# A change to a kernel

A Trainium2 kernel in raw Bass. Each change is traced through the code before it is run; then its result is given, and at the end why.

## The inputs

From the reference program:

~~~python
kernel_name = 'mk_adaln_ffn_d1_seqx_r8_3888e0'
~~~

The reference program's inputs, by name, type and shape:

~~~text
x: float32 [8, 128, 256]
cond_2048: float32 [8, 256]
L0_cond_Wq: float32 [128, 128]
L0_cond_Wk: float32 [128, 128]
L0_cond_Wv: float32 [128, 128]
L0_cond_b: float32 [1]
L0_ffn_w_gate: float32 [1024, 256]
L0_ffn_w_up: float32 [1024, 256]
L0_ffn_w_down: float32 [256, 1024]
L0_ffn_ln_weight: float32 [1024]
~~~

## The kernel

This version passes the check below. Parts that the changes do not touch are left out, as marked.

~~~python
import concourse.bass as bass
from concourse import mybir
from contextlib import ExitStack
B, C, T = 8, 128, 256
NH, DH = 16, 8
I = 1024
P = 128
NHP = NH // 2
QT = T // P
SPLITS = ((0, 0), (0, 1), (0, 2), (1, 0), (1, 1), (2, 0))
SLOTS = 8
MAX_ROWS = slice(5 * SLOTS + 6, 11 * SLOTS, SLOTS)
BIAS_ROWS = slice(5 * SLOTS + 7, 11 * SLOTS, SLOTS)
LOADS = 2 * len(SPLITS) + 2
SCALE = 1.0 / DH ** 0.5
NEG = 1.0e30
EPS = 1e-5
RMS_EPS = 1e-6
QMAX = 127.0
MAGIC = 12582912.0
GROUPS = (0, 1, 3, 5, B)
HEAD_COLS = 2 * (DH + 1)
PAIR_COLS = 2 * HEAD_COLS
BF16_ONES = 1.0019378662109375
LAG = 1
FIRST, LAST = -1, B
QK_SLOTS = {(-1, 3): 3, (-1, 5): 4, (0, 3): 5, (0, 5): 6, (2, 1): 7}
V_SLOTS = {(-1, 1): 1, (-1, 2): 2, (-1, 4): 3, (0, 1): 4, (1, 3): 5, (2, 3): 6, (3, 3): 7}
VALUES_AT = ((4, 5), (6,), (7,), (), (0,), (1,), (2,), (3,))
T_BANKS = 3
INTS_SLOT = (5, 3)
WEIGHT_SUM_SLOTS = {(-1, 2): (0,), (-1, 4): (1,), (-1, 6): (2,), (-1, 7): (3,), (0, 0): (4, 5)}
WEIGHT_TOTAL_SLOT = (1, 1)
EARLY = (("qk", 1), ("v", 0), ("qk", 2))
AHEAD = 3
KNOWN = B - 2
NP_RING = 8
RING = 4
def has(b):
    return 0 <= b < B
def steps(n):
    return range(8 if n < B else 4)
def extra_units(n, k):
    names = []
    if (n, k) in QK_SLOTS:
# ... lines 46 to 61 left out
def unit_numbers():
    order = list(EARLY)
    for n in range(FIRST, LAST + 1):
        for k in steps(n):
            pair = 8 * n + k - LAG
            ongoing = 0 <= pair < 8 * B
            halves = [("t", 2 * pair), ("t", 2 * pair + 1)] if ongoing else []
            if has(n + 1):
                order += halves[:1] + extra_units(n, k) + halves[1:]
# ... lines 71 to 74 left out
def adaln_ffn_kernel(nc, x, cond, wqkT, wvT, att_b, wgT, wuT, wdT, ln_w, out):
    f32 = mybir.dt.float32
    bf16 = mybir.dt.bfloat16
    ALU = mybir.AluOpType
    ACT = mybir.ActivationFunctionType
    AX = mybir.AxisListType
    bias_scr = nc.dram_tensor("bias_scr", (B, 2, 3, T), bf16).ap()
    ctx = ExitStack()
    with ctx:
        def sb(name, shape, dt):
            return ctx.enter_context(nc.sbuf_tensor(name, shape, dt))
        def pb(name, shape, dt):
            return ctx.enter_context(nc.psum_tensor(name, shape, dt))
        def sem(name):
            return ctx.enter_context(nc.semaphore(name))
# ... lines 90 to 100 left out
        ident_f = sb("ident_f", [P, P], f32)
# ... lines 102 to 128 left out
        w_inv = sb("w_inv", [P, 3], f32)
        ln_bc = sb("ln_bc", [P, I], f32)
        g_scale = sb("g_scale", [P, B], f32)
        g_half = sb("g_half", [P, B], f32)
        u_scale = sb("u_scale", [P, B], f32)
        u_sq = sb("u_sq", [P, B], f32)
        silu_g = sb("silu_g", [P, 2, 512], f32)
        hid = sb("hid", [P, 2, 2, 512], f32)
        hid_sq = sb("hid_sq", [P, I], f32)
        h_ssq = sb("h_ssq", [P, B], f32)
        hw = sb("hw", [P, 3, I], f32)
        h_amax = sb("h_amax", [P, B], f32)
        h_ms = sb("h_ms", [P, B], f32)
        half_neg = sb("half_neg", [P, 1], f32)
        h_rs = sb("h_rs", [P, B], f32)
        h_step = sb("h_step", [P, B], f32)
        u_down = sb("u_down", [P, B], f32)
        u_tmp = sb("u_tmp", [P, B], f32)
        u_eps = sb("u_eps", [P, B], f32)
        h_lim = sb("h_lim", [P, B], f32)
        h_qs = sb("h_qs", [P, B], f32)
        h_os = sb("h_os", [P, B], f32)
        h_m = sb("h_m", [P, 2, I], f32)
        h_T = sb("h_T", [P, 2, 8, P], bf16)
        o_sb = sb("o_sb", [P, 2, T], f32)
        s_ps = pb("s_ps", [P, 2, 2, 2, T], f32)
        t_ps = pb("t_ps", [P, T_BANKS, 2, T], f32)
        y_ps = pb("y_ps", [P, 512], f32)
        wqk_in = sem("wqk_in")
        wv_in = sem("wv_in")
        x_in = [sem(f"x_in{r}") for r in range(4)]
        mask_bc_in = [sem(f"mask_bc_in{r}") for r in range(4)]
        w_in = [sem(f"w_in{q}") for q in range(6)]
        ln_in = sem("ln_in")
        mask_in = sem("mask_in")
        bias_stored = sem("bias_stored")
# ... lines 165 to 183 left out
        unit_ready = sem("unit_ready")
        unit_free = [sem(f"unit_free{r}") for r in range(T_BANKS)]
        qk0_ready = sem("qk0_ready")
        q0_copied = sem("q0_copied")
# ... lines 188 to 190 left out
        pv_done = sem("pv_done")
        y_raw_ready = sem("y_raw_ready")
        yn_step = sem("yn_step")
        yq_scale = sem("yq_scale")
        scales_ready = sem("scales_ready")
        gu_ready = sem("gu_ready")
        silu_done = sem("silu_done")
        hid_done = sem("hid_done")
        sq_done = sem("sq_done")
        hw_done = sem("hw_done")
        amax_done = sem("amax_done")
        u_tmp_done = sem("u_tmp_done")
        step_done = sem("step_done")
        os_done = sem("os_done")
        hms_done = sem("hms_done")
        hs_pool = sem("hs_pool")
        gated = sem("gated")
        last_ints_ready = sem("last_ints_ready")
        last_ints_copied = sem("last_ints_copied")
        hm_done = sem("hm_done")
        hT_ready = sem("hT_ready")
        hT_copied = sem("hT_copied")
        down_ready = sem("down_ready")
        o_ready = sem("o_ready")
        unit = unit_numbers()
        def t_bank(u):
            return t_ps[:, u % T_BANKS].rearrange("p e t -> p (e t)")
        down_ps = [y_ps, t_bank(2)]
        def freed(name):
            return unit_free[unit[name] % T_BANKS]
        def wait_taken(engine, name):
            engine.wait_ge(freed(name), unit[name] // T_BANKS + 1)
        def load_part(queue, b, side, part):
            stack = (q_st, k_st)[side][b % RING]
            for slot in range(len(SPLITS)):
                if SPLITS[slot][side] == part:
                    queue.dma_start(stack[slot::SLOTS], parts[:, b % 2, side, part, :]).then_inc(stack_in[b % RING], 16)
        def load_mask(queue, r):
            b0, b1 = GROUPS[r], GROUPS[r + 1]
            queue.dma_start(mask_bc[:, b0:b1, :].rearrange("p b t -> p (b t)"),
                         cond[b0:b1].rearrange("b t -> (b t)").partition_broadcast(P)).then_inc(mask_bc_in[r], 16)
        def load_weights(queue, q):
            m, half = divmod(q, 2)
            n_a = (1, 1, 4)[m]
            src = (wgT, wuT, wdT)[m].rearrange("(h a p) n -> h p a n", p=P, a=n_a)[half]
            queue.dma_start(w_f[:, m, 1024 * half:1024 * half + 1024].rearrange("p (a n) -> p a n", a=n_a), src)\
              .then_inc(w_in[q], 16)
        def slot_number(n, k):
            return 8 * (n - (B - 1)) + k
        block = ctx.enter_context(nc.Block())
        @block.sync
        def _(sp):
            def load_x(r):
                b0, b1 = GROUPS[r], GROUPS[r + 1]
                sp.dma_start(x_sb[:, b0:b1, :], x[b0:b1].rearrange("b c t -> c b t")).then_inc(x_in[r], 16)
            def load_rows(b):
                if b < RING:
                    sp.wait_ge(q_zeroed, b + 1)
                    sp.wait_ge(k_zeroed, b + 1)
                    sp.wait_ge(small_const, 2)
                    sp.dma_start(q_st[b % RING][BIAS_ROWS], ones6[:, :, :].to_broadcast([6, NHP, T]))\
                      .then_inc(stack_in[b % RING], 16)
                else:
                    sp.wait_ge(unit_ready, unit["t", 16 * (b - RING + 1) - 1] + 1)
                    sp.dma_start(q_st[b % RING][MAX_ROWS], zeros6[:, :, :].to_broadcast([6, NHP, T]))\
                      .then_inc(stack_in[b % RING], 16)
            def load_bias(b):
                if b == 0:
                    sp.wait_ge(bias_stored, 16)
                sp.dma_start(k_st[b % RING][BIAS_ROWS],
                             bias_scr[b].rearrange("i k t -> (i k) t").unsqueeze(1).to_broadcast([6, NHP, T]))\
                  .then_inc(stack_in[b % RING], 16)
            def load_high(b, side):
                sp.wait_ge(hi_ready, b + 1)
                load_part(sp, b, side, 0)
            def load_low(b, sides):
                for part in (1, 2):
                    sp.wait_ge(parts_step, 3 * b + 1 + part)
                    for side in sides:
                        load_part(sp, b, side, part)
            def load_max_rows(b, tau):
                g = 2 * b + tau
                wait_taken(sp, ("rows", g))
                sp.dma_start(q_st[b % RING][MAX_ROWS, 4 * tau:4 * tau + 4, :], nm_rows[:, g % 2, :])\
                  .then_inc(nm_in[g % 2], 16)
# ... lines 276 to 288 left out
            for n in range(FIRST, LAST + 1):
# ... lines 290 to 295 left out
                if n == 3:
                    sp.dma_start(ln_bc[:, :], ln_w.partition_broadcast(P)).then_inc(ln_in, 16)
                if has(n + 2):
                    load_high(n + 2, 1)
# ... lines 300 to 314 left out
        def _(pool):
# ... lines 316 to 318 left out
            pool.memset(ident_b[:, :], 0.0).then_inc(ident_ready, 1)
            pool.memset(ident_f[:, :], 0.0).then_inc(ident_ready, 1)
            pool.wait_ge(mask_in, 32)
            pool.tensor_scalar(bias_t[:, 0, :], mask8[:, :], -1.0, NEG / SCALE, ALU.add, ALU.mult).then_inc(bias_step, 1)
            pool.tensor_scalar(bias_t[:, 1, :], mask8[:, :], b8[:, 0:1], 1.0 / SCALE, ALU.mult, ALU.mult)\
                .then_inc(bias_step, 1)
            pool.wait_ge(bias_step, 2)
            pool.tensor_tensor(bias_t[:, 0, :], bias_t[:, 0, :], bias_t[:, 1, :], ALU.add).then_inc(bias_step, 1)
            pool.wait_ge(bias_step, 3)
            pool.tensor_scalar(bias_parts[:, 0, 0, :], bias_t[:, 0, :], 1.0, 1.0, ALU.mult, ALU.mult).then_inc(bias_step, 1)
# ... lines 329 to 341 left out
            def negate_maxes(b, tau):
# ... lines 343 to 347 left out
                if g:
                    pool.wait_ge(unit_ready, unit["rows", g - 1] + 1)
                pool.tensor_scalar(part[0], m, -1.0, 1.0, ALU.mult, ALU.mult).then_inc(nm_step, 1)
                pool.wait_ge(nm_step, 5 * g + 1)
                pool.tensor_tensor(r[0], m, part[0], ALU.add).then_inc(nm_step, 1)
                pool.wait_ge(nm_step, 5 * g + 2)
                pool.tensor_scalar(part[1], r[0], -1.0, 1.0, ALU.mult, ALU.mult).then_inc(nm_step, 1)
                pool.wait_ge(nm_step, 5 * g + 3)
                pool.tensor_tensor(r[1], r[0], part[1], ALU.add).then_inc(nm_step, 1)
                pool.wait_ge(nm_step, 5 * g + 4)
                pool.tensor_scalar(part[2], r[1], -1.0, 1.0, ALU.mult, ALU.mult).then_inc(nm_step, 1)
# ... lines 359 to 376 left out
            def quantize_weights(step):
                m, k = divmod(step, 3)
                if k == 0:
                    pool.wait_ge(wscale_step, 3)
                    pool.wait_ge(abs_done, 6)
                    pool.tensor_scalar(w_f[:, m, :], w_f[:, m, :], w_inv[:, m:m + 1], MAGIC, ALU.mult, ALU.add)\
                        .then_inc(w_rounded, 1)
                elif k == 1:
                    pool.wait_ge(w_rounded, m + 1)
                    pool.tensor_scalar(w_f[:, m, :], w_f[:, m, :], MAGIC + 1.0, MAGIC - 1.0, ALU.min, ALU.max)\
                        .then_inc(w_clipped, 1)
                else:
                    pool.wait_ge(w_clipped, m + 1)
                    pool.tensor_scalar(w_q[:, m, :], w_f[:, m, :], 1.0, -MAGIC, ALU.mult, ALU.add)\
                        .then_inc(w_ready, 1)
            weight_steps = {2: ((), (0,)), 3: ((), (1,)), 4: ((), (2,)), 5: ((3, 4), (5,)), 6: ((6, 7), (8,))}
            split_parts(1)
            for n in range(FIRST, LAST + 1):
                if has(n):
                    negate_maxes(n, 1)
                if has(n + 3):
                    split_parts(n + 3)
                for step in weight_steps.get(n, ((), ()))[0]:
                    quantize_weights(step)
                if has(n + 1):
                    negate_maxes(n + 1, 0)
                for step in weight_steps.get(n, ((), ()))[1]:
                    quantize_weights(step)
            pool.wait_ge(ln_in, 16)
            def weight_hidden(u):
                b, f = divmod(u, 2)
                pool.wait_ge(hid_done, u + 1)
                if b >= 3:
                    pool.wait_ge(hm_done, 2 * b - 4)
                pool.tensor_tensor(hw[:, b % 3, 512 * f:512 * f + 512], hid[:, b % 2, f, :],
                                   ln_bc[:, 512 * f:512 * f + 512], ALU.mult).then_inc(hw_done, 1)
            def hidden_rms(b):
                c = slice(b, b + 1)
                pool.wait_ge(hms_done, b + 1)
                pool.tensor_tensor(h_rs[:, c], h_ms[:, c], half_neg[:, :], ALU.pow).then_inc(hs_pool, 1)
                pool.wait_ge(hs_pool, 2 * b + 1)
                pool.tensor_scalar(h_lim[:, c], h_ms[:, c], h_rs[:, c], u_eps[:, c], ALU.mult, ALU.mult)\
                    .then_inc(hs_pool, 1)
            for b in range(B + 1):
                if b < B:
                    weight_hidden(2 * b)
                if b >= 1:
                    hidden_rms(b - 1)
                if b < B:
                    weight_hidden(2 * b + 1)
        @block.scalar
        def _(act):
            def take(name):
                act.wait_ge(unit_ready, unit[name] + 1)
                return t_bank(unit[name])
            def exponentials(t):
                src = take(("t", t))
                if t >= NP_RING:
                    act.wait_ge(pv_done, (t - NP_RING) // 2 + 1)
                act.activation(probs[:, t % NP_RING].rearrange("p e t -> p (e t)"), src, ACT.Exp, scale=SCALE)\
                   .then_inc(freed(("t", t)), 1)
            def copy_qk(b):
                src = take(("qk", b))
                if b >= 4:
                    act.wait_ge(parts_step, 3 * (b - 4) + 1)
                act.activation(qk_f[:, b % 4].rearrange("p a t -> p (a t)"), src, ACT.Copy)\
                   .then_inc(freed(("qk", b)), 1)
            def place_values(b):
                src = take(("v", b))
                vv = src[:, 0:QT * C].rearrange("p (a s d) -> p a s d", s=2, d=DH)
                dst = v_pad[:, b].rearrange("p k a (s n) -> p (k a) s n", s=2)
                act.activation(dst[:, :, :, 0:DH], vv, ACT.Copy).then_inc(freed(("v", b)), 1)
            def copy_max_rows(g):
                src = take(("rows", g))
                if g >= 2:
                    act.wait_ge(nm_in[g % 2], 16 * (g // 2))
                act.activation(nm_rows[:, g % 2, :], src.bitcast(bf16)[0:24, 0:QT * P], ACT.Copy)\
                   .then_inc(freed(("rows", g)), 1)
            def quantize_y(b):
                act.wait_ge(yq_scale, 3 * b + 3)
                if b:
                    act.wait_ge(unit_ready, unit["ints", b - 1] + 1)
                src = take(("ych", b))
                act.activation(y_m[:, :], src[:, 0:T], ACT.Copy, bias=MAGIC, scale=y_qs[:, b:b + 1])\
                    .then_inc(freed(("ych", b)), 1)
            def copy_y_ints(b):
                src = take(("ints", b))
                act.activation(ffn_x[:, :, b, :], src[:, 0:T].rearrange("p (a c) -> p a c", a=QT), ACT.Copy, bias=-MAGIC)\
                    .then_inc(freed(("ints", b)), 1)
            def copy_y(b):
                act.wait_ge(pv_done, 8 * (b + 1))
                if b:
                    act.wait_ge(unit_ready, unit["ypos", b - 1] + 1)
                act.activation(y_raw[:, :, :].rearrange("p a t -> p (a t)"), y_ps[:, :], ACT.Copy)\
                    .then_inc(y_raw_ready, 1)
            def sum_weights(q):
                m, part = divmod(q, 2)
                act.wait_ge(w_in[q], 16)
                if q:
                    act.wait_ge(abs_done, q)
                act.activation(hid_sq[:, :], w_f[:, m, 1024 * part:1024 * part + 1024], ACT.Abs,
                               accum_out=w_abs[:, q:q + 1]).then_inc(abs_done, 1)
# ... lines 479 to 495 left out
            def tanh_unit(u):
                b, f = divmod(u, 2)
                if u == 0:
                    act.wait_ge(scales_ready, 6)
                act.wait_ge(gu_ready, u + 1)
                if u >= 2:
                    act.wait_ge(hid_done, u - 1)
                act.activation(silu_g[:, f, :], s_ps[:, f, 0].rearrange("p a t -> p (a t)"), ACT.Tanh,
                               scale=g_half[:, b:b + 1]).then_inc(silu_done, 1)
            def silu_unit(u):
                b, f = divmod(u, 2)
                if b == KNOWN:
                    act.wait_ge(scales_ready, 12)
                act.wait_ge(gu_ready, u + 1)
                act.wait_ge(hid_done, u - 1)
                act.activation(silu_g[:, f, :], s_ps[:, f, 0].rearrange("p a t -> p (a t)"), ACT.Silu,
                               scale=g_scale[:, b:b + 1]).then_inc(silu_done, 1)
            def square_hidden(b):
                act.wait_ge(hid_done, 2 * b + 2)
                if b:
                    act.wait_ge(sq_done, b)
                act.activation(hid_sq[:, :], hid[:, b % 2].rearrange("p f n -> p (f n)"), ACT.Square,
                               accum_out=h_ssq[:, b:b + 1]).then_inc(sq_done, 1)
            def hidden_mean(b):
                act.wait_ge(sq_done, b + 1)
                act.activation(h_ms[:, b:b + 1], h_ssq[:, b:b + 1], ACT.Copy, bias=RMS_EPS, scale=u_sq[:, b:b + 1])\
                    .then_inc(hms_done, 1)
            def copy_last_ints():
                act.wait_ge(last_ints_ready, 1)
                act.activation(ffn_x[:, :, B - 1, :], t_bank(2)[:, 0:T].rearrange("p (a c) -> p a c", a=QT), ACT.Copy,
                               bias=-MAGIC).then_inc(last_ints_copied, 1)
            def copy_hidden_t(b, f):
                act.wait_ge(hT_ready, 2 * b + f + 1)
                if b >= 2 and f == 0:
                    act.wait_ge(down_ready, b - 1)
                act.activation(h_T[:, b % 2, 4 * f:4 * f + 4].rearrange("p a t -> p (a t)"), t_bank(f), ACT.Copy,
                               bias=-MAGIC).then_inc(hT_copied, 1)
            for n in range(FIRST, LAST + 1):
                for k in steps(n):
# ... lines 535 to 538 left out
                    if k == 0 and has(n - 2):
                        quantize_y(n - 2)
                    if ongoing:
                        exponentials(2 * pair)
# ... lines 543 to 557 left out
                    if ongoing and has(n + 1):
                        exponentials(2 * pair + 1)
                    for q in WEIGHT_SUM_SLOTS.get((n, k), ()):
                        sum_weights(q)
                    s = slot_number(n, k)
                    if 0 < s and s % 2:
                        tanh_unit(s // 2)
                    if s in (5, 9):
                        square_hidden(s // 4 - 1)
                    if s in (7, 11):
                        hidden_mean(s // 4 - 1)
            for b in range(AHEAD, B + 3):
                if b < B:
                    silu_unit(2 * b)
                if has(b - 1):
                    square_hidden(b - 1)
                if b < B:
                    silu_unit(2 * b + 1)
                if has(b - 1):
                    hidden_mean(b - 1)
                if b == AHEAD:
                    quantize_y(B - 1)
                if b == AHEAD + 1:
                    copy_last_ints()
                if has(b - 3):
                    copy_hidden_t(b - 3, 0)
                    copy_hidden_t(b - 3, 1)
        @block.vector
        def _(dve):
            def clear_stacks(r):
                dve.memset(q_st[r][:, :, :].rearrange("p h t -> p (h t)").bitcast(f32), 0.0).then_inc(q_zeroed, 1)
                dve.memset(k_st[r][:, :, :].rearrange("p h t -> p (h t)").bitcast(f32), BF16_ONES).then_inc(k_zeroed, 1)
            clear_stacks(0)
            blocks = v_pad[:, :, :, :, :].rearrange("p b k a n -> p (b k a) n")
            dve.memset(blocks[:, :, DH + 1:HEAD_COLS], 0.0).then_inc(v_zeroed, 1)
            heads = v_pad[:, :, :, :, :].rearrange("p b k a (s n) -> p (b k a s) n", s=2)
# ... lines 594 to 609 left out
            def mean_weights():
                wait_taken(dve, ("total", 0))
                dve.tensor_reduce(w_sums[:, :], w_tot[:, :].rearrange("p (m q) -> p m q", q=2), AX.X, ALU.add)\
                   .then_inc(wscale_step, 1)
                dve.wait_ge(wscale_step, 1)
                dve.tensor_scalar(w_mean[:, :], w_sums[:, :], 1.0 / (I * T), EPS, ALU.mult, ALU.max)\
                   .then_inc(wscale_step, 1)
                dve.wait_ge(wscale_step, 2)
                dve.reciprocal(w_inv[:, :], w_mean[:, :]).then_inc(wscale_step, 1)
            def normalize_y(b):
                u = unit["ypos", b]
                y = t_bank(u).rearrange("p (a n) -> p a n", n=32)[:, :, 0:2 * (DH + 1)]
                y = y.rearrange("p a (s n) -> p a s n", s=2)
                dve.wait_ge(unit_ready, u + 1)
                dve.reciprocal(y_rec[:, :, :].unsqueeze(3), y[:, :, :, DH:DH + 1]).then_inc(yn_step, 1)
                dve.wait_ge(yn_step, b + 1)
                if b:
                    dve.wait_ge(unit_ready, unit["ych", b - 1] + 1)
                dve.tensor_tensor(y_n[:, :, :].rearrange("p q (a s d) -> p (q a) s d", s=2, d=DH), y[:, :, :, 0:DH],
                                  y_rec[:, :, :].unsqueeze(3).to_broadcast([P, 16, 2, DH]), ALU.mult)\
                   .then_inc(freed(("ypos", b)), 1)
            def scale_y(b):
                u = unit["ych", b]
                dve.wait_ge(unit_ready, u + 1)
                dve.tensor_reduce(y_amax[:, b:b + 1], t_bank(u)[:, 0:T], AX.X, ALU.max,
                                  apply_absolute_value=True).then_inc(yq_scale, 1)
                dve.wait_ge(yq_scale, 3 * b + 1)
                dve.tensor_scalar(y_step[:, b:b + 1], y_amax[:, b:b + 1], EPS, 1.0 / QMAX, ALU.max, ALU.mult)\
                   .then_inc(yq_scale, 1)
                dve.wait_ge(yq_scale, 3 * b + 2)
                dve.reciprocal(y_qs[:, b:b + 1], y_step[:, b:b + 1]).then_inc(yq_scale, 1)
            def scale_tokens(g):
                c = slice(0, KNOWN) if g == 0 else slice(KNOWN, B)
                dve.tensor_scalar(g_scale[:, c], y_step[:, c], w_mean[:, 0:1], None, ALU.mult).then_inc(scales_ready, 1)
                dve.tensor_scalar(g_half[:, c], y_step[:, c], w_mean[:, 0:1], 0.5, ALU.mult, ALU.mult)\
                   .then_inc(scales_ready, 1)
                dve.tensor_scalar(u_scale[:, c], y_step[:, c], w_mean[:, 1:2], None, ALU.mult).then_inc(scales_ready, 1)
                dve.wait_ge(scales_ready, 6 * g + 3)
                dve.scalar_tensor_tensor(out=u_sq[:, c], in0=u_scale[:, c], scalar=1.0 / I, in1=u_scale[:, c],
                                         op0=ALU.mult, op1=ALU.mult).then_inc(scales_ready, 1)
                dve.tensor_scalar(u_down[:, c], u_scale[:, c], w_mean[:, 2:3], None, ALU.mult).then_inc(scales_ready, 1)
                dve.tensor_scalar(u_tmp[:, c], u_scale[:, c], 1.0 / EPS, None, ALU.mult).then_inc(u_tmp_done, 1)
                dve.wait_ge(u_tmp_done, g + 1)
                dve.reciprocal(u_eps[:, c], u_tmp[:, c]).then_inc(scales_ready, 1)
            def tanh_gate_times_up(u):
                b, f = divmod(u, 2)
                dve.wait_ge(silu_done, u + 1)
                dve.scalar_tensor_tensor(out=silu_g[:, f, :], in0=silu_g[:, f, :], scalar=1.0,
                                         in1=s_ps[:, f, 0].rearrange("p a t -> p (a t)"), op0=ALU.add, op1=ALU.mult)\
                   .then_inc(gated, 1)
                dve.wait_ge(gated, u + 1)
                if b >= 2:
                    dve.wait_ge(hw_done, u - 3)
                    dve.wait_ge(sq_done, b - 1)
                dve.scalar_tensor_tensor(out=hid[:, b % 2, f, :], in0=silu_g[:, f, :], scalar=g_half[:, b:b + 1],
                                         in1=s_ps[:, f, 1].rearrange("p a t -> p (a t)"), op0=ALU.mult, op1=ALU.mult)\
                   .then_inc(hid_done, 1)
            def gate_times_up(u):
                b, f = divmod(u, 2)
                dve.wait_ge(silu_done, u + 1)
                if b >= 2:
                    dve.wait_ge(hw_done, u - 3)
                    dve.wait_ge(sq_done, b - 1)
                dve.tensor_tensor(hid[:, b % 2, f, :], silu_g[:, f, :], s_ps[:, f, 1].rearrange("p a t -> p (a t)"),
                                  ALU.mult).then_inc(hid_done, 1)
            def hidden_maximum(b):
                dve.wait_ge(hw_done, 2 * b + 2)
                dve.tensor_reduce(h_amax[:, b:b + 1], hw[:, b % 3, :], AX.X, ALU.max, apply_absolute_value=True)\
                   .then_inc(amax_done, 1)
            def hidden_steps(b, k):
                c = slice(b, b + 1)
                if k == 0:
                    dve.wait_ge(hs_pool, 2 * b + 2)
                    dve.wait_ge(amax_done, b + 1)
                    dve.tensor_scalar(h_step[:, c], h_amax[:, c], h_lim[:, c], 1.0 / QMAX, ALU.max, ALU.mult)\
                       .then_inc(step_done, 1)
                elif k == 1:
                    dve.wait_ge(step_done, 2 * b + 1)
                    dve.reciprocal(h_qs[:, c], h_step[:, c]).then_inc(step_done, 1)
                elif k == 2:
                    dve.wait_ge(step_done, 2 * b + 2)
                    if b >= 2:
                        dve.wait_ge(hT_ready, 2 * b - 2)
                    for f in range(2):
                        cols = slice(512 * f, 512 * f + 512)
                        dve.tensor_scalar(h_m[:, b % 2, cols], hw[:, b % 3, cols], h_qs[:, c], MAGIC, ALU.mult, ALU.add)\
                           .then_inc(hm_done, 1)
                else:
                    dve.tensor_scalar(h_os[:, c], h_step[:, c], h_rs[:, c], u_down[:, c], ALU.mult, ALU.mult)\
                       .then_inc(os_done, 1)
            def add_residual(b):
                dve.wait_ge(down_ready, b + 1)
                dve.wait_ge(os_done, b + 1)
                if b >= 2:
                    dve.wait_ge(out_done[b % 2], 16 * (b // 2))
                dve.scalar_tensor_tensor(out=o_sb[:, b % 2, :], in0=down_ps[b % 2][:, 0:T], scalar=h_os[:, b:b + 1],
                                         in1=x_sb[:, b, :], op0=ALU.mult, op1=ALU.add).then_inc(o_ready, 1)
            for n in range(FIRST, LAST + 1):
                for k in steps(n):
# ... lines 709 to 714 left out
                    if has(n + 1):
                        b = n + 1
                        c = 8 * b + k
                        v, qt = divmod(k, 2)
                        tau, s = divmod(v, 2)
                        dve.wait_ge(s_ready, c + 1)
                        if b >= 2 and k % 4 == 0:
                            dve.wait_ge(nm_step, 5 * (2 * (b - 2) + tau) + 5)
                        dst = maxes[:, b % 2, tau, 8 * qt:8 * qt + 8].rearrange("p (i s e) -> p i s e", s=2, e=2)
                        dve.tensor_reduce(dst[:, :, s, :], s_ps[:, c % 2], AX.X, ALU.max).then_inc(s_maxed, 1)
                    s = slot_number(n, k)
                    if s == 0:
                        scale_tokens(0)
                    if 0 < s and s % 2:
                        u = s // 2
                        tanh_gate_times_up(u)
                        if u == 4:
                            hidden_steps(0, 0)
                            hidden_steps(0, 1)
                        if u in (2, 4):
                            hidden_maximum(u // 2 - 1)
                        if u == 5:
                            hidden_steps(0, 2)
                            hidden_steps(0, 3)
            normalize_y(B - 1)
            for b in range(AHEAD, B + 5):
                if b < B:
                    gate_times_up(2 * b)
                if b == AHEAD:
                    scale_y(B - 1)
                if has(b - 2):
                    hidden_steps(b - 2, 0)
                    hidden_steps(b - 2, 1)
                if has(b - 5):
                    add_residual(b - 5)
                if has(b - 1):
                    hidden_maximum(b - 1)
                if b < B:
                    gate_times_up(2 * b + 1)
                if b == AHEAD:
                    scale_tokens(1)
                if has(b - 2):
                    hidden_steps(b - 2, 2)
                    hidden_steps(b - 2, 3)
        @block.tensor
        def _(pe):
            def give(name):
                u = unit[name]
                if u >= T_BANKS:
                    pe.wait_ge(unit_free[u % T_BANKS], u // T_BANKS)
                return t_bank(u)
            def add_weight_sums():
                dst = give(("total", 0))
                pe.wait_ge(small_const, 4)
                pe.wait_ge(abs_done, 6)
                pe.matmul(dst[:, 0:6], ones_f[:, :], w_abs[:, :], start=True, stop=True).then_inc(unit_ready, 1)
            def project_qk(b):
                dst = give(("qk", b))
                if b in GROUPS:
                    pe.wait_ge(x_in[GROUPS.index(b)], 16)
                for side in range(2):
                    last = pe.matmul(dst[:, side * T:side * T + T], wqk_sb[:, side, :], x_sb[:, b, :],
                                     start=True, stop=True)
                last.then_inc(unit_ready, 1)
            def project_v(b):
                dst = give(("v", b))
                if b == 0:
                    pe.wait_ge(wv_in, 16)
                for kt in range(QT):
                    last = pe.matmul(dst[:, kt * C:kt * C + C], x_sb[:, b, kt * P:kt * P + P], wv_sb[:, :],
                                     start=True, stop=True)
                last.then_inc(unit_ready, 1)
            def scores(b, k, i, e):
                v, qt = divmod(k, 2)
                c = 8 * b + k
                if i == 0 and e == 0:
# ... lines 791 to 800 left out
            def scores_t(pair, i, e):
# ... lines 802 to 809 left out
                if e == 0:
                    pe.wait_ge(unit_free[u % T_BANKS], u // T_BANKS)
                rows = slice(64 * i, 64 * i + 64)
                mm = pe.matmul(t_ps[:, u % T_BANKS, e, :], k_st[b % RING][rows, hp, kt * P:kt * P + P],
# ... lines 814 to 835 left out
            def transpose_maxes(g):
                dst = give(("rows", g)).bitcast(bf16)
                pe.wait_ge(ident_ready, 4)
                pe.wait_ge(nm_step, 5 * g + 5)
                for qt in range(QT):
                    last = pe.transpose(dst[0:24, qt * P:qt * P + P],
                                        nm_parts[:, qt].rearrange("p i k h -> p (i k h)"), ident_b[:, :])
                last.then_inc(unit_ready, 1)
            def y_to_positions(b):
                dst = give(("ypos", b))
                pe.wait_ge(y_raw_ready, b + 1)
                for qt in range(QT):
                    for tau in range(2):
                        a = 2 * qt + tau
                        last = pe.transpose(dst[:, a * P:a * P + P], y_raw[:, tau, qt * P:qt * P + P], ident_f[:, :])
                last.then_inc(unit_ready, 1)
            def y_to_channels(b):
                dst = give(("ych", b))
                wait_taken(pe, ("ypos", b))
                for qt in range(QT):
                    last = pe.transpose(dst[:, qt * P:qt * P + P], y_n[:, qt, :], ident_f[:, :])
                last.then_inc(unit_ready, 1)
            def y_ints_to_positions(b):
                dst = give(("ints", b))
                wait_taken(pe, ("ych", b))
                for tt in range(QT):
                    last = pe.transpose(dst[:, tt * P:tt * P + P], y_m[:, tt * P:tt * P + P], ident_f[:, :])
                last.then_inc(unit_ready, 1)
            def keep_array_busy(times):
                for _ in range(times):
                    pe.matmul(y_ps[:, :], idle_rows[:, 0:P], idle_rows[:, :],
                              start=True, stop=True)
# ... lines 868 to 879 left out
            keep_array_busy(8)
            def gate_and_up(u):
                b, f = divmod(u, 2)
                if u == 0:
                    pe.wait_ge(w_ready, 2)
                    pe.wait_ge(s_maxed, 8 * B)
                if b < B - 1:
                    wait_taken(pe, ("ints", b))
                else:
                    pe.wait_ge(last_ints_copied, 1)
                if u >= 2:
                    pe.wait_ge(hid_done, u - 1)
                for m in range(2):
                    for a in range(QT):
                        last = pe.matmul(s_ps[:, f, m].rearrange("p a t -> p (a t)"), ffn_x[:, a, b, :],
                                         w_q[:, m, a * I + 512 * f:a * I + 512 * f + 512],
                                         start=(a == 0), stop=(a == QT - 1))
                last.then_inc(gu_ready, 1)
            def transpose_hidden(b, f):
                pe.wait_ge(hm_done, 2 * b + f + 1)
                if b == 0 and f == 0:
                    for r in range(T_BANKS):
                        pe.wait_ge(unit_free[r], len(range(r, len(unit), T_BANKS)))
                if b:
                    pe.wait_ge(hT_copied, 2 * b + f - 1)
                for c in range(4):
                    last = pe.transpose(t_bank(f)[:, c * P:c * P + P],
                                        h_m[:, b % 2, 512 * f + c * P:512 * f + c * P + P], ident_f[:, :])
                last.then_inc(hT_ready, 1)
            def last_ints_to_positions():
                for r in range(T_BANKS):
                    pe.wait_ge(unit_free[r], len(range(r, len(unit), T_BANKS)))
                for tt in range(QT):
                    last = pe.transpose(t_bank(2)[:, tt * P:tt * P + P], y_m[:, tt * P:tt * P + P], ident_f[:, :])
                last.then_inc(last_ints_ready, 1)
            def down(b):
                pe.wait_ge(hT_copied, 2 * b + 2)
                if b == 0:
                    pe.wait_ge(w_ready, 3)
                    pe.wait_ge(y_raw_ready, B)
                if b == 1:
                    pe.wait_ge(last_ints_copied, 1)
                if b >= 2:
                    pe.wait_ge(o_ready, b - 1)
                for c in range(8):
                    last = pe.matmul(down_ps[b % 2][:, 0:T], h_T[:, b % 2, c, :], w_q[:, 2, c * T:c * T + T],
                                     start=(c == 0), stop=(c == 7))
                last.then_inc(down_ready, 1)
            def due_values(n, k):
                b = n - (k < 3)
                for w in VALUES_AT[k]:
                    if has(b):
                        values(8 * b + w)
            for n in range(FIRST, LAST + 1):
                for k in steps(n):
# ... lines 935 to 968 left out
                    for e in range(2):
                        if together:
                            scores(n + 1, k, 1, e)
                            scores_t(pair, 0, e)
                    s = slot_number(n, k)
                    if s >= 0 and s % 2 == 0:
                        gate_and_up(s // 2)
            gate_and_up(2 * AHEAD)
            y_to_positions(B - 1)
            for b in range(AHEAD, B + 4):
                if b < B:
                    gate_and_up(2 * b + 1)
                if b == AHEAD:
                    y_to_channels(B - 1)
                if b + 1 < B:
                    gate_and_up(2 * b + 2)
                if b == AHEAD + 1:
                    last_ints_to_positions()
                if has(b - 3):
                    transpose_hidden(b - 3, 0)
                if has(b - 4):
                    down(b - 4)
                if has(b - 3):
                    transpose_hidden(b - 3, 1)
_INS = ["x", "cond", "wqkT", "wvT", "att_b", "wgT", "wuT", "wdT", "ln_w"]
def kernel(x, cond_2048, L0_cond_Wq, L0_cond_Wk, L0_cond_Wv, L0_cond_b, L0_ffn_w_gate, L0_ffn_w_up,
           L0_ffn_w_down, L0_ffn_ln_weight):
    import numpy as np
    import concourse.bacc as bacc
    from concourse.bass_utils import run_bass_kernel_spmd as run
    def by_row_order(w):
        w = np.asarray(w).reshape(2, 2, 2, 2, DH, C)
        return np.ascontiguousarray(w.transpose(5, 1, 4, 0, 3, 2).reshape(C, C))
    def t(w):
        return np.ascontiguousarray(np.asarray(w).T)
    wqkT = np.concatenate([by_row_order(L0_cond_Wq), by_row_order(L0_cond_Wk)], axis=1)
    given = [np.ascontiguousarray(x), np.ascontiguousarray(cond_2048), wqkT, t(L0_cond_Wv), np.ascontiguousarray(L0_cond_b), t(L0_ffn_w_gate),
             t(L0_ffn_w_up), t(L0_ffn_w_down), np.ascontiguousarray(L0_ffn_ln_weight)]
    nc = bacc.Bacc("TRN2", target_bir_lowering=False, num_devices=1)
    arrays, args = {}, []
    for name, a in zip(_INS, given):
        arrays["in_" + name] = a
        args.append(nc.dram_tensor("in_" + name, a.shape, mybir.dt.from_np(a.dtype), kind="ExternalInput").ap())
    out = nc.dram_tensor("out_0", (B, C, T), mybir.dt.float32, kind="ExternalOutput").ap()
    adaln_ffn_kernel(nc, *args, out)
    return run(nc, [arrays], core_ids=[0]).results[0]["out_0"]
~~~

## The check

Each version is built for the chip and then run in the instruction-level simulator with its race detector on. The run must end, and the outputs must be finite and agree with the reference within bounds. A version can fail by a data race, a semaphore race, a deadlock, NaN or inf, wrong values, a read of memory that it has not written, or a refusal by the build. The simulator fills memory that was never written with NaN and refuses most reads of bytes that still belong to an earlier tile.

## Change 1, to the kernel above

~~~diff
--- before.py
+++ after.py
@@ -33,6 +33,7 @@
 WEIGHT_TOTAL_SLOT = (1, 1)
 EARLY = (("qk", 1), ("v", 0), ("qk", 2))
 AHEAD = 3
+HIDDEN_T_AT = {3: (1,), 4: (2,), 5: (3, 4), 6: (5,), 7: (6,)}
 KNOWN = B - 2
 NP_RING = 8
 RING = 4
@@ -148,7 +149,7 @@
         h_lim = sb("h_lim", [P, B], f32)
         h_qs = sb("h_qs", [P, B], f32)
         h_os = sb("h_os", [P, B], f32)
-        h_m = sb("h_m", [P, 2, I], f32)
+        h_m = sb("h_m", [P, 3, I], f32)
         h_T = sb("h_T", [P, 2, 8, P], bf16)
         o_sb = sb("o_sb", [P, 2, T], f32)
         s_ps = pb("s_ps", [P, 2, 2, 2, T], f32)
@@ -197,7 +198,8 @@
         silu_done = sem("silu_done")
         hid_done = sem("hid_done")
         sq_done = sem("sq_done")
-        hw_done = sem("hw_done")
+        low_product = sem("low_product")
+        high_product = sem("high_product")
         amax_done = sem("amax_done")
         u_tmp_done = sem("u_tmp_done")
         step_done = sem("step_done")
@@ -208,6 +210,7 @@
         last_ints_ready = sem("last_ints_ready")
         last_ints_copied = sem("last_ints_copied")
         hm_done = sem("hm_done")
+        last_hm_done = sem("last_hm_done")
         hT_ready = sem("hT_ready")
         hT_copied = sem("hT_copied")
         down_ready = sem("down_ready")
@@ -403,13 +406,12 @@
                 for step in weight_steps.get(n, ((), ()))[1]:
                     quantize_weights(step)
             pool.wait_ge(ln_in, 16)
-            def weight_hidden(u):
-                b, f = divmod(u, 2)
-                pool.wait_ge(hid_done, u + 1)
+            def weight_low_half(b):
+                pool.wait_ge(hid_done, 2 * b + 1)
                 if b >= 3:
-                    pool.wait_ge(hm_done, 2 * b - 4)
-                pool.tensor_tensor(hw[:, b % 3, 512 * f:512 * f + 512], hid[:, b % 2, f, :],
-                                   ln_bc[:, 512 * f:512 * f + 512], ALU.mult).then_inc(hw_done, 1)
+                    pool.wait_ge(hm_done, b - 2)
+                pool.tensor_tensor(hw[:, b % 3, 0:512], hid[:, b % 2, 0, :], ln_bc[:, 0:512], ALU.mult)\
+                    .then_inc(low_product, 1)
             def hidden_rms(b):
                 c = slice(b, b + 1)
                 pool.wait_ge(hms_done, b + 1)
@@ -417,13 +419,24 @@
                 pool.wait_ge(hs_pool, 2 * b + 1)
                 pool.tensor_scalar(h_lim[:, c], h_ms[:, c], h_rs[:, c], u_eps[:, c], ALU.mult, ALU.mult)\
                     .then_inc(hs_pool, 1)
-            for b in range(B + 1):
-                if b < B:
-                    weight_hidden(2 * b)
-                if b >= 1:
-                    hidden_rms(b - 1)
-                if b < B:
-                    weight_hidden(2 * b + 1)
+            def round_hidden(b):
+                pool.wait_ge(step_done, 2 * b + 2)
+                if b >= 3:
+                    pool.wait_ge(hT_ready, 2 * b - 4)
+                pool.tensor_scalar(h_m[:, b % 3, :], hw[:, b % 3, :], h_qs[:, b:b + 1], MAGIC, ALU.mult, ALU.add)\
+                    .then_inc(hm_done, 1)
+            weight_low_half(0)
+            weight_low_half(1)
+            hidden_rms(0)
+            weight_low_half(2)
+            round_hidden(0)
+            hidden_rms(1)
+            round_hidden(1)
+            hidden_rms(2)
+            for b in range(AHEAD, B):
+                weight_low_half(b)
+                round_hidden(b - 1)
+                hidden_rms(b)
         @block.scalar
         def _(act):
             def take(name):
@@ -564,24 +577,28 @@
                         tanh_unit(s // 2)
                     if s in (5, 9):
                         square_hidden(s // 4 - 1)
-                    if s in (7, 11):
                         hidden_mean(s // 4 - 1)
-            for b in range(AHEAD, B + 3):
-                if b < B:
-                    silu_unit(2 * b)
-                if has(b - 1):
-                    square_hidden(b - 1)
-                if b < B:
-                    silu_unit(2 * b + 1)
-                if has(b - 1):
-                    hidden_mean(b - 1)
+            def take_hidden_t(b):
+                copy_hidden_t(b, 0)
+                copy_hidden_t(b, 1)
+            silu_unit(2 * AHEAD)
+            square_hidden(AHEAD - 1)
+            hidden_mean(AHEAD - 1)
+            silu_unit(2 * AHEAD + 1)
+            quantize_y(B - 1)
+            for b in range(AHEAD, B):
+                square_hidden(b)
+                hidden_mean(b)
                 if b == AHEAD:
-                    quantize_y(B - 1)
+                    take_hidden_t(0)
                 if b == AHEAD + 1:
                     copy_last_ints()
-                if has(b - 3):
-                    copy_hidden_t(b - 3, 0)
-                    copy_hidden_t(b - 3, 1)
+                if b + 1 < B:
+                    silu_unit(2 * b + 2)
+                    silu_unit(2 * b + 3)
+                for c in HIDDEN_T_AT[b]:
+                    take_hidden_t(c)
+            take_hidden_t(B - 1)
         @block.vector
         def _(dve):
             def clear_stacks(r):
@@ -659,7 +676,7 @@
                    .then_inc(gated, 1)
                 dve.wait_ge(gated, u + 1)
                 if b >= 2:
-                    dve.wait_ge(hw_done, u - 3)
+                    dve.wait_ge((low_product, high_product)[f], b - 1)
                     dve.wait_ge(sq_done, b - 1)
                 dve.scalar_tensor_tensor(out=hid[:, b % 2, f, :], in0=silu_g[:, f, :], scalar=g_half[:, b:b + 1],
                                          in1=s_ps[:, f, 1].rearrange("p a t -> p (a t)"), op0=ALU.mult, op1=ALU.mult)\
@@ -668,35 +685,41 @@
                 b, f = divmod(u, 2)
                 dve.wait_ge(silu_done, u + 1)
                 if b >= 2:
-                    dve.wait_ge(hw_done, u - 3)
+                    dve.wait_ge((low_product, high_product)[f], b - 1)
                     dve.wait_ge(sq_done, b - 1)
                 dve.tensor_tensor(hid[:, b % 2, f, :], silu_g[:, f, :], s_ps[:, f, 1].rearrange("p a t -> p (a t)"),
                                   ALU.mult).then_inc(hid_done, 1)
+            def weight_high_half(b):
+                dve.wait_ge(hid_done, 2 * b + 2)
+                if b == 0:
+                    dve.wait_ge(ln_in, 16)
+                if b >= 3:
+                    dve.wait_ge(hm_done, b - 2)
+                dve.tensor_tensor(hw[:, b % 3, 512:I], hid[:, b % 2, 1, :], ln_bc[:, 512:I], ALU.mult)\
+                   .then_inc(high_product, 1)
             def hidden_maximum(b):
-                dve.wait_ge(hw_done, 2 * b + 2)
+                dve.wait_ge(low_product, b + 1)
+                dve.wait_ge(high_product, b + 1)
                 dve.tensor_reduce(h_amax[:, b:b + 1], hw[:, b % 3, :], AX.X, ALU.max, apply_absolute_value=True)\
                    .then_inc(amax_done, 1)
-            def hidden_steps(b, k):
+            def hidden_steps(b):
                 c = slice(b, b + 1)
-                if k == 0:
-                    dve.wait_ge(hs_pool, 2 * b + 2)
-                    dve.wait_ge(amax_done, b + 1)
-                    dve.tensor_scalar(h_step[:, c], h_amax[:, c], h_lim[:, c], 1.0 / QMAX, ALU.max, ALU.mult)\
-                       .then_inc(step_done, 1)
-                elif k == 1:
-                    dve.wait_ge(step_done, 2 * b + 1)
-                    dve.reciprocal(h_qs[:, c], h_step[:, c]).then_inc(step_done, 1)
-                elif k == 2:
-                    dve.wait_ge(step_done, 2 * b + 2)
-                    if b >= 2:
-                        dve.wait_ge(hT_ready, 2 * b - 2)
-                    for f in range(2):
-                        cols = slice(512 * f, 512 * f + 512)
-                        dve.tensor_scalar(h_m[:, b % 2, cols], hw[:, b % 3, cols], h_qs[:, c], MAGIC, ALU.mult, ALU.add)\
-                           .then_inc(hm_done, 1)
-                else:
-                    dve.tensor_scalar(h_os[:, c], h_step[:, c], h_rs[:, c], u_down[:, c], ALU.mult, ALU.mult)\
-                       .then_inc(os_done, 1)
+                dve.wait_ge(hs_pool, 2 * b + 2)
+                dve.wait_ge(amax_done, b + 1)
+                dve.tensor_scalar(h_step[:, c], h_amax[:, c], h_lim[:, c], 1.0 / QMAX, ALU.max, ALU.mult)\
+                   .then_inc(step_done, 1)
+                dve.wait_ge(step_done, 2 * b + 1)
+                dve.reciprocal(h_qs[:, c], h_step[:, c]).then_inc(step_done, 1)
+                dve.tensor_scalar(h_os[:, c], h_step[:, c], h_rs[:, c], u_down[:, c], ALU.mult, ALU.mult)\
+                   .then_inc(os_done, 1)
+            def round_last_hidden():
+                b = B - 1
+                dve.wait_ge(step_done, 2 * b + 2)
+                dve.wait_ge(hT_ready, 2 * b - 4)
+                for f in range(2):
+                    cols = slice(512 * f, 512 * f + 512)
+                    dve.tensor_scalar(h_m[:, b % 3, cols], hw[:, b % 3, cols], h_qs[:, b:b + 1], MAGIC,
+                                      ALU.mult, ALU.add).then_inc(last_hm_done, 1)
             def add_residual(b):
                 dve.wait_ge(down_ready, b + 1)
                 dve.wait_ge(os_done, b + 1)
@@ -728,34 +751,33 @@
                     if 0 < s and s % 2:
                         u = s // 2
                         tanh_gate_times_up(u)
+                        if u % 2:
+                            weight_high_half(u // 2)
                         if u == 4:
-                            hidden_steps(0, 0)
-                            hidden_steps(0, 1)
+                            hidden_steps(0)
                         if u in (2, 4):
                             hidden_maximum(u // 2 - 1)
                         if u == 5:
-                            hidden_steps(0, 2)
-                            hidden_steps(0, 3)
+                            hidden_steps(1)
             normalize_y(B - 1)
-            for b in range(AHEAD, B + 5):
-                if b < B:
-                    gate_times_up(2 * b)
+            hidden_maximum(AHEAD - 1)
+            for b in range(AHEAD, B):
+                gate_times_up(2 * b)
                 if b == AHEAD:
                     scale_y(B - 1)
-                if has(b - 2):
-                    hidden_steps(b - 2, 0)
-                    hidden_steps(b - 2, 1)
-                if has(b - 5):
-                    add_residual(b - 5)
-                if has(b - 1):
-                    hidden_maximum(b - 1)
-                if b < B:
-                    gate_times_up(2 * b + 1)
+                hidden_steps(b - 1)
+                gate_times_up(2 * b + 1)
+                weight_high_half(b)
                 if b == AHEAD:
                     scale_tokens(1)
-                if has(b - 2):
-                    hidden_steps(b - 2, 2)
-                    hidden_steps(b - 2, 3)
+                if has(b - 4):
+                    add_residual(b - 4)
+                hidden_maximum(b)
+            add_residual(B - 4)
+            hidden_steps(B - 1)
+            round_last_hidden()
+            for b in range(B - 3, B):
+                add_residual(b)
         @block.tensor
         def _(pe):
             def give(name):
@@ -896,19 +918,20 @@
                                          start=(a == 0), stop=(a == QT - 1))
                 last.then_inc(gu_ready, 1)
             def transpose_hidden(b, f):
-                pe.wait_ge(hm_done, 2 * b + f + 1)
-                if b == 0 and f == 0:
-                    for r in range(T_BANKS):
-                        pe.wait_ge(unit_free[r], len(range(r, len(unit), T_BANKS)))
+                if b < B - 1:
+                    pe.wait_ge(hm_done, b + 1)
+                else:
+                    pe.wait_ge(last_hm_done, f + 1)
+                if b == 0:
+                    pe.wait_ge(unit_free[f], len(range(f, len(unit), T_BANKS)))
                 if b:
                     pe.wait_ge(hT_copied, 2 * b + f - 1)
                 for c in range(4):
                     last = pe.transpose(t_bank(f)[:, c * P:c * P + P],
-                                        h_m[:, b % 2, 512 * f + c * P:512 * f + c * P + P], ident_f[:, :])
+                                        h_m[:, b % 3, 512 * f + c * P:512 * f + c * P + P], ident_f[:, :])
                 last.then_inc(hT_ready, 1)
             def last_ints_to_positions():
-                for r in range(T_BANKS):
-                    pe.wait_ge(unit_free[r], len(range(r, len(unit), T_BANKS)))
+                pe.wait_ge(unit_free[2], len(range(2, len(unit), T_BANKS)))
                 for tt in range(QT):
                     last = pe.transpose(t_bank(2)[:, tt * P:tt * P + P], y_m[:, tt * P:tt * P + P], ident_f[:, :])
                 last.then_inc(last_ints_ready, 1)
@@ -975,21 +998,26 @@
                         gate_and_up(s // 2)
             gate_and_up(2 * AHEAD)
             y_to_positions(B - 1)
-            for b in range(AHEAD, B + 4):
-                if b < B:
-                    gate_and_up(2 * b + 1)
+            gate_and_up(2 * AHEAD + 1)
+            for b in range(AHEAD, B):
                 if b == AHEAD:
                     y_to_channels(B - 1)
+                if b == AHEAD:
+                    transpose_hidden(0, 0)
+                    transpose_hidden(0, 1)
+                if b == AHEAD + 1:
+                    last_ints_to_positions()
                 if b + 1 < B:
                     gate_and_up(2 * b + 2)
-                if b == AHEAD + 1:
-                    last_ints_to_positions()
-                if has(b - 3):
-                    transpose_hidden(b - 3, 0)
-                if has(b - 4):
-                    down(b - 4)
-                if has(b - 3):
-                    transpose_hidden(b - 3, 1)
+                    gate_and_up(2 * b + 3)
+                for c in HIDDEN_T_AT[b]:
+                    down(c - 1)
+                    transpose_hidden(c, 0)
+                    transpose_hidden(c, 1)
+            down(B - 2)
+            transpose_hidden(B - 1, 0)
+            transpose_hidden(B - 1, 1)
+            down(B - 1)
 _INS = ["x", "cond", "wqkT", "wvT", "att_b", "wgT", "wuT", "wdT", "ln_w"]
 def kernel(x, cond_2048, L0_cond_Wq, L0_cond_Wk, L0_cond_Wv, L0_cond_b, L0_ffn_w_gate, L0_ffn_w_up,
            L0_ffn_w_down, L0_ffn_ln_weight):
~~~

### Trace

1. The hunks in order.
- `HIDDEN_T_AT` is new: 3:(1), 4:(2), 5:(3,4), 6:(5), 7:(6).
- `h_m` goes from 2 to 3 slots.
- `hw_done` is split into `low_product` and `high_product`; `last_hm_done` is added.
- Pool: `weight_low_half`, `hidden_rms` and `round_hidden` in a new order. `hm_done` now counts once per batch, on Pool.
- Scalar: `hidden_mean` moves to slots 5 and 9; the tail is reordered.
- Vector: new waits before writing `hid`, plus `weight_high_half`, merged `hidden_steps`, `round_last_hidden` and a reordered tail.
- Tensor: `transpose_hidden` reads `h_m[:, b % 3]`; the bank waits are narrowed; the tail is reordered.

2. Writers of each semaphore. `low_product` and `hm_done` are incremented by Pool alone; `high_product` and `last_hm_done` by Vector alone. `step_done` comes from `hidden_steps` in the order 0 (u=4), 1 (u=5), 2..6 (tail b=3..7), 7, so 2b+1 and 2b+2 match. None of these counts mixes two engines.

3. `hw`, three slots. Does a new product overwrite live data?
- Low half b=3 (slot 0) waits `hm_done >= 1`, so `round_hidden(0)` has read it. That rounding waited `step_done >= 2`, which follows `amax_done >= 1`, so the maximum's read is covered too.
- High half b=3 waits the same value, and Vector has itself passed `amax_done >= 1` in `hidden_steps(0)`.
- b=7 (slot 1): `hm_done >= 5` means `round_hidden(4)` is done.

The reads are covered as well: `hidden_maximum(b)` waits both products at b+1, and `round_hidden(b)` follows it through `step_done`. Pool reading its own low half is thus ordered by semaphores, not by program order.

4. `hid`, two slots. Rewriting `hid[:, 0, 0]` for b=2 waits `low_product >= 1` and `sq_done >= 1`; rewriting `hid[:, 0, 1]` waits `high_product >= 1`. Pool no longer reads f=1, and Vector's own read is waited for by semaphore. The last, b=7, uses 6 and 6, which is batch 5 in slot 1. `weight_high_half(b)` waits `hid_done >= 2b+2`. `ln_bc` is guarded on Vector by `ln_in >= 16` at b=0.

5. `h_m`, three slots. `round_hidden(3)` writes slot 0 after `hT_ready >= 2`, both transposes of batch 0. `round_hidden(6)` needs 8, batch 3. `round_last_hidden` (b=7, slot 1) needs 10, batch 4, because 7%3 = 4%3 = 1. PE reads after `hm_done >= b+1`, or after `last_hm_done >= f+1` for b=7, matching the two column halves. Vector's low-half read of `hw` follows `low_product >= 8`. The slot arithmetic holds.

6. Removed bank waits. `last_ints_to_positions` now waits only for bank 2, yet reads `y_m`, written by `quantize_y(B - 1)`, whose increment goes to the bank of `("ych", 7)`. That bank number depends on `unit_numbers`, partly left out. Could `y_m` be read early? PE issues `transpose_hidden(0, 0)` and `(0, 1)` at b=3, each waiting out the whole of bank 0 and bank 1, before the bank 2 wait at b=4. All three banks are therefore drained whichever one holds it. Each `transpose_hidden(0, f)` writes only `t_bank(f)`, for which it waits.

7. Banks reused later. Transpose (b,f) waits `hT_copied >= 2b+f-1`, exactly the copy of (b-1,f). `h_T[b%2]` is rewritten after `down_ready >= b-1`. `down(1)` into bank 2 waits `last_ints_copied`; `down(b)` for b>=2 waits `o_ready >= b-1`. `gate_and_up(u)` still waits `hid_done >= u-1`, covering both readers of `s_ps[:, f]`. No PSUM collision appears.

8. Deadlock, first part.
- Pool runs low 0, low 1, rms 0, low 2 (`hid_done` 5), round 0. Vector at u=4 has published `hid_done` 5, then `hidden_steps(0)` needs `hs_pool` 2, which rms 0 gives before low 2 blocks; `hms_done` 1 comes from slot 5.
- `hidden_steps(1)` at u=5 needs `hs_pool` 4: round 0 is satisfied, and rms 1 needs the mean from slot 9.
- At u=2 and u=4 the maxima of 0 and 1 follow the high halves made at u=1 and u=3.

9. Deadlock, b=3 and b=4.
- Scalar does silu 6, mean 2, silu 7, then `quantize_y(7)`, needing `yq_scale` 24. Vector does `hidden_maximum(2)`, gate 6, then `scale_y(7)`, needing PE's `y_to_channels(7)`. Beyond the wait for ints 3 that gate 6 has already passed, PE's gate 7 wants only `hid_done` 6. That resolves.
- `hidden_steps(2)` needs rms 2, fed by mean 2, already issued.
- PE transposes batch 0, Scalar copies it, PE issues gates 8 and 9 (`hid_done` 7, 8), then down 0 and transposes of 1.
- At b=4 last ints precede gates 10 and 11, and Scalar takes them before silu 10. `add_residual(0)` needs down 0, issued during b=3.

10. Deadlock, the double entry b=5. PE runs down 2 (`o_ready` 1), transposes 3, down 3 (`o_ready` 2), transposes 4. Vector supplies `o_ready` 2 from `add_residual(1)`, which waits for down 1 and `os_done` 2 and for no later down. Transposes 4 need `hm_done` 5: Pool low 5 (`hid_done` 11), round 4 (`step_done` 10, `hT_ready` 4), all available. Scalar takes 3 (`down_ready` 2) and 4 (`down_ready` 3), with down 2 already before those transposes.

11. Deadlock, the end.
- b=6: down 4 needs `o_ready` 3 from `add_residual(2)`, which Vector issues in b=6 after down 2.
- b=7: down 5 needs `o_ready` 4, from `add_residual(3)`. Pool low 7 (`hm_done` 5), round 6 (`step_done` 14, `hT_ready` 8), rms 7 (`hms_done` 8).
- After the loop `add_residual(4)` needs down 4; it gives `o_ready` 5 for down 6. `hidden_steps(7)` and the last rounding feed transposes 7. `add_residual(5)` gives `o_ready` 6 for down 7. Every residual 0..7 is issued once and in order, as is every transpose and down.

12. Scalars and values. `silu_unit(12)` waits `scales_ready >= 12`, and mean 6 follows it, so `u_sq` is ready for Scalar's mean, and `u_eps` and `u_down` reach Pool and Vector through `hms_done` and `hs_pool`. `h_os` moved earlier but still follows `hs_pool` and the wait on `h_step`; its reader waits `os_done`. Rounding on Pool uses the multiply-then-add form that `quantize_weights` uses, on SBUF float32; the Trainium skill bars GpSimd from PSUM, which no new Pool operand touches. The product and the MAGIC constant are unchanged.

13. Space. `h_m` grows by 1024 × 4 = 4096 bytes per partition. Several allocations are left out, so no total can be formed; the visible large ones leave room against roughly 208 KiB.

14. Weighing. No fault was found. The riskiest new access is the read of `y_m` in `last_ints_to_positions` after its waits were narrowed; it is closed by that function's own `pe.wait_ge(unit_free[2], len(range(2, len(unit), T_BANKS)))`. Next is `h_m[:, 1]` for batch 7, closed by `dve.wait_ge(hT_ready, 2 * b - 4)`. The forecast is a pass; the remaining doubt lies in the unseen lines and in the space total.

Verdict before the run: it passes the check (chance of passing: 90 in 100).

### Result

The version passed the check. It also gave the right result on a Trainium2 chip.

## Why change 1 passed

A near version deadlocked:

~~~text
DeadlockException: Deadlock detected!
simulate(): machine quiescent with 23 timeline(s) still parked — deadlock:
  Core 0: PE waits for ACT, ACT waits for PE.
  Core 0: PE is stuck at I-3314 (Matmult, kernel.py:948): last_ints_copied (Sem171) is 0 and must be >= 1. ACT I-
~~~

From that version to this one:

~~~diff
--- before.py
+++ after.py
@@ -590,7 +590,7 @@
                 square_hidden(b)
                 hidden_mean(b)
-                if b + 1 == AHEAD + 1:
+                if b == AHEAD:
                     take_hidden_t(0)
-                if b + 1 == B - 1:
+                if b == AHEAD + 1:
                     copy_last_ints()
                 if b + 1 < B:
@@ -1006,5 +1006,5 @@
                     transpose_hidden(0, 0)
                     transpose_hidden(0, 1)
-                if b + 1 == B - 1:
+                if b == AHEAD + 1:
                     last_ints_to_positions()
                 if b + 1 < B:
~~~

The fragile place is the position of the last-ints hand-off. The rule comes from the code: `down(1)` runs `pe.wait_ge(last_ints_copied, 1)`, and only `copy_last_ints` raises that semaphore, after PE's own `last_ints_to_positions`. PE must therefore issue those transposes before `down(1)`.

`HIDDEN_T_AT[4]` is `(2,)`, so `down(1)` falls at b=4. Here `if b == AHEAD + 1:` puts `last_ints_to_positions()` at b=4, ahead of gates 10 and 11 and of `down(1)`. Scalar runs `copy_last_ints()` at b=4 after `hidden_mean(4)`, before `silu_unit(10)` and `take_hidden_t(2)`. Neither side needs anything later from the other.

The near version used `if b + 1 == B - 1:` on both engines, which is b=6. PE then reached `down(1)` at b=4 with its own source transposes two trips away. The message agrees: a PE Matmult waits with `last_ints_copied (Sem171) is 0 and must be >= 1`. The ACT entry is cut off. Likely it is the copy of hidden batch 2, waiting for `hT_ready >= 5`, while the transposes of batches 0 and 1 give only 4 and those of batch 2 follow `down(1)`. Its `copy_last_ints()` at b=6 is never reached.

The other hand-offs close by their counts, such as `dve.wait_ge(hT_ready, 2 * b - 4)` for `h_m` slot 1.

The trace in hindsight. The forecast was right. Steps 7 and 9 decided it: step 7 notes that `down(1)` waits for `last_ints_copied`, and step 9 places the last ints before gates 10 and 11 on PE and before silu 10 on Scalar. The trace did not join the two into the ordering against `down(1)`, and step 14 ranked the `y_m` read as riskiest instead. That read is indeed closed, by the bank 2 wait in `last_ints_to_positions` itself.

Step 13 rested on left-out allocations; the build's acceptance settles the space doubt. The chip run, reported separately, gave the right result.

To carry over. When an engine's tail is reordered, find each wait whose semaphore is raised by another engine in answer to this engine's own work, and check that this work is issued before the wait: here `last_ints_to_positions()` before `down(1)`, with `copy_last_ints()` ahead of any Scalar wait on PE work issued after `down(1)`.
